# Patch embedding, gated attention and grouped-expert mixture layer with anchor experts

A Trainium2 kernel in raw Bass, and a series of changes to it. Each change is traced through the code, then its result is given.

The kernel embeds 1184 tokens in 11 tiles, runs attention in six blocks, and routes each token to six of 32 experts and one of 16 anchors. Token rows are scattered into one list per expert or anchor in `rows_d`, and `dve` computes a table that gives each of 112 tiles its list rows and weight columns, and the A and X tiles their output slot. For each tile `sp` loads rows into `G`, `pe` transposes and multiplies, `act` and `dve` copy, activate and weigh, and `pool` scatters the results by row number into `sums_d`. The full tiles' results `Y` and the final `parts` overlay columns of `W`. Counting semaphores such as `T_ps`, `U_ps`, `D_ps`, `meta_ok`, `acc_ok` and the `sent_` family order the engines, and at the end `sp` loads seven rows per token, which `dve` adds to `h`.

## The inputs

The reference program's inputs, by name, type and shape:

~~~text
x: float32 [32, 3, 96, 96]
cls_tok: float32 [1, 1, 256]
L0_tok_W: float32 [256, 768]
L0_tok_b: float32 [256]
L0_tok_pos_embd: float32 [1, 36, 256]
L0_attn_Wq: float32 [256, 256]
L0_attn_Wk: float32 [256, 256]
L0_attn_Wv: float32 [256, 256]
L0_attn_Wo: float32 [256, 256]
L0_attn_Wg1: float32 [256, 16]
L0_attn_Wg2: float32 [16, 256]
L0_attn_ln_w: float32 [256]
L0_attn_ln_b: float32 [256]
L0_ffn_gate_weight: float32 [32, 256]
L0_ffn_gate_bias: float32 [32]
L0_ffn_w_gate: float32 [32, 256, 128]
L0_ffn_w_up: float32 [32, 256, 128]
L0_ffn_w_down: float32 [32, 128, 256]
L0_ffn_shared_w_gate: float32 [256, 128]
L0_ffn_shared_w_up: float32 [256, 128]
L0_ffn_shared_w_down: float32 [128, 256]
L0_ffn_anchor_w_gate: float32 [16, 256, 64]
L0_ffn_anchor_w_up: float32 [16, 256, 64]
L0_ffn_anchor_w_down: float32 [16, 64, 256]
~~~

## The kernel

This version passes the check below. Parts that the changes do not touch are left out, as marked.

~~~python
from contextlib import ExitStack
import numpy as np
import concourse.bass as bass
from concourse import mybir
F32 = mybir.dt.float32
I32 = mybir.dt.int32
U32 = mybir.dt.uint32
ALU = mybir.AluOpType
ACT = mybir.ActivationFunctionType
AX = mybir.AxisListType
P = 128
D = 256
KC = D // P
IMAGES, PATCHES = 32, 36
SEQ = PATCHES + 1
TOKENS = IMAGES * SEQ
PC = 3 * 16 * 16 // P
HEADS, HD = 16, 16
TT = 3 * SEQ
TP = 112
TILES = [TT] * (IMAGES // 3) + [IMAGES % 3 * SEQ]
NT = len(TILES)
BLOCKS = [[0, 1], [2, 3], [4, 5], [6, 7], [8, 9], [10]]
NB = len(BLOCKS)
BT = 2 * TT
SIZES = [sum(TILES[t] for t in tiles) for tiles in BLOCKS]
FIRST = [tiles[0] * TT for tiles in BLOCKS]
STRIPS = P // 32
PAIRS = HEADS // 2
EPS = 1e-5
EXPERTS, GROUPS, TOPK = 32, 4, 6
GE = EXPERTS // GROUPS
ANCHORS = 16
LISTS = EXPERTS + ANCHORS
CHOICES = TOPK + 1
RANKED = EXPERTS + 2
TAKEN = 2.0 ** 100
ROUTED_SCALE, ANCHOR_ALPHA = 0.2, 0.1
HIDDEN, ANCHOR_HIDDEN = P, P // 2
UP_COLS, ANCHOR_UP_COLS = KC * 2 * HIDDEN, KC * 2 * ANCHOR_HIDDEN
WX, ANCHOR_WX = UP_COLS + D, ANCHOR_UP_COLS + D
ANCHOR_COLS = ANCHORS * ANCHOR_WX
W_COLS = EXPERTS * WX + ANCHOR_COLS
LIST_ROWS = TOKENS
DUMMY_ROW = P + LISTS * LIST_ROWS
ALPHA_COL = D + EXPERTS
TO_ROW = EXPERTS + 1
ROW = ALPHA_COL + 1 + TO_ROW
SUM_ROWS = NT * TP
OWN_ROWS = CHOICES * NT
SPARE_ROW = TP * OWN_ROWS + 8
ROWS_PACKED = -(-TOKENS * TOPK // P)
LAST_FILLED = TOKENS * TOPK % P
FULL = -(-(TOKENS * TOPK - EXPERTS * (P - 1)) // P)
MIXED = ROWS_PACKED - FULL
EXTRAS = EXPERTS - 1
ANCHOR_PACKED = -(-TOKENS // P)
ANCHOR_TILES = ANCHOR_PACKED + ANCHORS - 1
KINDS = "A" * ANCHOR_TILES + "FFX" * 12 + "XM" * 6 + "XMM" * 13
XT = len(KINDS)
INDEX = [KINDS[:i].count(k) for i, k in enumerate(KINDS)]
TILE_AXIS, EXTRA_AXIS = 1000, 2000
RING = D + 1
GB = 6
PL = 3 * EXPERTS + ANCHORS
def routed(i):
    return KINDS[i] != "A"
def summed(i):
    return KINDS[i] != "F"
def sums_before(i):
    return sum(summed(k) for k in range(i))
def copied_by_act(i):
    return KINDS[i] != "F"
def copies_before(i):
    return sum(copied_by_act(k) == copied_by_act(i) for k in range(i))
def number_of(i):
    return {"A": 0, "F": TILE_AXIS, "M": TILE_AXIS + FULL, "X": EXTRA_AXIS}[KINDS[i]] + INDEX[i]
FIRST_ROUTED = ANCHOR_TILES
EARLY_COLS = 19482
TRI4 = 3 * LISTS
SMALL = TRI4 + 23
PIECES = [[(0, 4), (4, 8), (8, NT)]] * (CHOICES - 1) + [[(0, 4), (4, 7), (7, 9), (9, 10), (10, NT)]]
assert KINDS.count("F") == FULL and KINDS.count("M") == MIXED and KINDS.count("X") == EXTRAS
assert all(KINDS[:i].count("X") >= min(EXTRAS, INDEX[i] + 1) for i in range(XT) if KINDS[i] == "M")
assert FULL * D <= ANCHOR_COLS and XT <= P
LATE_PIECES = 10
BIG = 3.0e38
def build(nc, pt, wt, posr, brow, wqkv, wo, wg1, wg2, lnwb, gwt, gbias, sgu, sd, wx,
          ident_c, cmask_c, turn_c, parity_c, cs_c, before_c, small_c, out):
    with ExitStack() as ctx:
        def sb(name, shape, dt=F32):
            return ctx.enter_context(nc.sbuf_tensor(name, shape, dt))
        def sem(name):
            return ctx.enter_context(nc.semaphore(name))
        W = sb("W", [P, W_COLS])
# ... lines 96 to 156 left out
        padrow = dense(ROW)
        mixed = spent[:, 0:MIXED * RING]
        mixed_rows = mixed.bitcast(I32)
        ident = sb("ident", [P, P])
        turn = sb("turn", [P, P])
        parity = sb("parity", [P, 2])
        ones = sb("ones", [P, P])
        small = sb("small", [P, SMALL])
        of_lists = small[:, 0:3 * LISTS].rearrange("p (q l) -> p q l", q=3)
        iota_a, base0, tri4 = small[:, LISTS:LISTS + ANCHORS], small[:, 2 * LISTS:3 * LISTS], small[:, TRI4:TRI4 + 16]
        pcol, number, of_number, tile_number, spare_row, last_tile, first_w = (small[:, TRI4 + 16 + q:TRI4 + 17 + q]
                                                                                  for q in range(7))
        ring = sb("ring", [P, ANCHOR_PACKED * RING])
        h = sb("h", [P, NT, D])
        ring_rows = ring[:, :].bitcast(I32)
        token_row = sb("token_row", [P, 2, NT], I32)
        to_rows = sb("to_rows", [P, NT])
        spare = sb("spare", [P, 2])
        e_sb = sb("e_sb", [P, 2 * HEADS * TT])
        energy = e_sb[:, :].rearrange("p (u h t) -> p u h t", u=2, h=HEADS)
        stats = sb("stats", [P, 2, 6])
# ... lines 178 to 195 left out
        chosen = sb("chosen", [P, 2, LISTS])
        base = sb("base", [P, LISTS])
        warm = sb("warm", [P, 1])
        least = sb("least", [P, 2 * GROUPS])
# ... lines 200 to 208 left out
        def later(n):
            v = e_sb[:, at[0]:at[0] + n]
            at[0] += n
            assert at[0] <= 2 * HEADS * TT
            return v
        G = later(GB * ROW).rearrange("p (u r) -> p u r", u=GB)
        GT = later(2 * D).rearrange("p (u k s) -> p u k s", u=2, k=KC)
        S = later(2 * P).rearrange("p (u s) -> p u s", u=2)
        H = later(2 * P).rearrange("p (u s) -> p u s", u=2)
# ... lines 218 to 220 left out
        UPW = sb("UPW", [P, 2, UP_COLS])
        wcol = sb("wcol", [P, XT])
        tok_full = sb("tok_full", [P, FULL], I32)
        Y = W[:, 0:FULL * D].rearrange("p (f d) -> p f d", d=D)
        parts = W[0:TP, 0:CHOICES * NT * D].rearrange("p (c t d) -> p c t d", c=CHOICES, t=NT)
        B = [ctx.enter_context(nc.psum_tensor(f"B{i}", [P, 512], F32)) for i in range(8)]
        rows_d = nc.dram_tensor("rows_d", [DUMMY_ROW + 2 * P, ROW], F32).ap()
        sums_d = nc.dram_tensor("sums_d", [SPARE_ROW + P, D], F32).ap()
# ... lines 229 to 249 left out
        T_ps, U_ps, silu_ok, H_ok, upw_ok, D_ps, Y_ok = (
            sem("T_ps"), sem("U_ps"), sem("silu_ok"), sem("H_ok"), sem("upw_ok"), sem("D_ps"), sem("Y_ok"))
        meta_ok, acc_ok, ring_ok, ids_ok, spared = sem("meta_ok"), sem("acc_ok"), sem("ring_ok"), sem("ids_ok"), sem("spared")
        sent_anchor, sent_full, sent_mixed = sem("sent_anchor"), sem("sent_full"), sem("sent_mixed")
        fin_ld = [[sem(f"fin_ld{c}_{q}") for q in range(len(PIECES[c]))] for c in range(CHOICES)]
        fin_ok, out_st = sem("fin_ok"), sem("out_st")
        block = ctx.enter_context(nc.Block())
        def entry(engine, q, i, top):
            return nc.values_load(table[0:1, q, bass.ds(i, 1)], engines=(engine,), min_val=0, max_val=top,
                                  skip_runtime_bounds_check_because="the table is computed within these bounds")
        def patch_view(b):
            lo = PC * FIRST[b]
            return patches[:, lo:lo + PC * SIZES[b]].rearrange("p (c t) -> p c t", c=PC)
        def load_chunk(eng, c):
            n = SIZES[0]
            eng.dma_start(w_patch[:, c, :], wt[:, c, :]).then_inc(chunk[c], 16)
            eng.dma_start(patches[:, c * n:(c + 1) * n], pt[:, c * n:(c + 1) * n]).then_inc(chunk[c], 16)
        def stage(j):
            return tuple(b if 0 <= b < NB else None for b in (j + 1, j, j - 1, j - 2))
        def up_bank(b):
            return B[0] if b < 2 else B[4 + b % 2]
        def down_bank(b):
            return B[0] if b < 3 else B[7] if b == 3 else up_bank(b)
        def within(b, t):
            return t - BLOCKS[b][0], (t - BLOCKS[b][0]) * TT
        @block.sync
        def _(sp):
# ... lines 277 to 280 left out
            for dst, src in ((w_g1, wg1), (w_g2, wg2)):
                sp.dma_start(dst[:, :], src).then_inc(ld["gates"], 16)
            for dst, src in ((ident, ident_c), (small, small_c)):
                sp.dma_start(dst[:, :], src).then_inc(ld["consts"], 16)
            def load_patches(b):
                lo = PC * FIRST[b]
                sp.dma_start(patches[:, lo:lo + PC * SIZES[b]], pt[:, lo:lo + PC * SIZES[b]]).then_inc(ld[f"patch{b}"], 16)
            load_patches(1)
            sp.dma_start(w_qkv[:, :, :], wqkv).then_inc(ld["consts"], 16)
# ... lines 290 to 297 left out
                load_patches(b)
            sp.wait_ge(ini, 6)
            of_list = rows_d[0:LISTS * LIST_ROWS, :].rearrange("(l r) n -> r l n", r=LIST_ROWS)
            for half in range(2):
                sp.dma_start(of_list[half * P:(half + 1) * P, :, :],
                             padrow[:, :].unsqueeze(1).to_broadcast([P, LISTS, ROW])).then_inc(empty, 16)
            sp.dma_start(W[:, 0:late[0]], wx[:, 0:late[0]]).then_inc(ld["lists"], 16)
            for half in range(2):
                sp.dma_start(rows_d[DUMMY_ROW + half * P:DUMMY_ROW + (half + 1) * P, :], padrow[:, :]).then_inc(ini_d, 16)
            of_choice = sums_d[1:1 + TP * OWN_ROWS, :].rearrange("(p c t) d -> p c t d", c=CHOICES, t=NT)
            n = TILES[-1]
            sp.dma_start(of_choice[n:TP, :, NT - 1, :], padrow[n:TP, 0:D].unsqueeze(1).to_broadcast([TP - n, CHOICES, D])).then_inc(ini_d, 16)
            sp.dma_start(of_choice[TT:TP, :, 0:NT - 1, :].rearrange("p c t d -> p c (t d)"),
                         h[TT:TP, 0:NT - 1, :].rearrange("p t d -> p (t d)").unsqueeze(1)
                         .to_broadcast([TP - TT, CHOICES, (NT - 1) * D])).then_inc(ini_d, 16)
            sp.wait_ge(h_emb, NB)
            sp.dma_start(W[:, late[0]:late[1]], wx[:, late[0]:late[1]]).then_inc(ld["late0"], 16)
            sp.wait_ge(h2_ok, NT)
            for p in range(LATE_PIECES):
                width = -(-(late[2] - late[1]) // LATE_PIECES)
                lo = late[1] + p * width
                hi = min(lo + width, late[2])
                sp.dma_start(W[:, lo:hi], wx[:, lo:hi]).then_inc(ld["late1"], 16)
            sp.wait_ge(scat_anchor, 16 * NT)
            sp.wait_ge(ini_d, 16 * 4)
            sp.wait_ge(table_ok, 1)
            sp.wait_ge(av_ps, NT)
            def load_rows(i):
                if i == FIRST_ROUTED:
                    sp.wait_ge(scat, 16 * NT * TOPK)
                if i >= GB:
                    sp.wait_ge(T_ps, i - GB + 1)
                    sp.wait_ge(meta_ok, i - GB + 1)
                row = entry(mybir.EngineType.SP, 1, i, DUMMY_ROW + P)
                sp.dma_start(G[:, i % GB, :], rows_d[bass.ds(row, P), :]).then_inc(g_ld[i % GB], 16)
            def load_part(c):
                k = c + 1 if c < TOPK else 0
                for q, (lo, hi) in enumerate(PIECES[k]):
                    sp.dma_start(parts[:, k, lo:hi, :], of_choice[:, c, lo:hi, :]).then_inc(fin_ld[k][q], 16)
            for i in range(XT):
                load_rows(i)
                if i == XT - 16:
                    sp.wait_ge(sent_anchor, 16 * ANCHOR_PACKED)
                    sp.wait_ge(sent_full, 16 * FULL)
                    load_part(TOPK)
            sp.wait_ge(D_ps, XT)
            sp.wait_ge(sent_mixed, 16 * MIXED)
            for c in range(TOPK):
                load_part(c)
            out_v = out.rearrange("(p t) n -> p t n", t=NT)
            for q, (lo, hi) in enumerate(PIECES[-1]):
                sp.wait_ge(fin_ok, q + 1)
                sp.dma_start(out_v[:, lo:hi, :], h[0:TP, lo:hi, :]).then_inc(out_st, 16)
            sp.wait_ge(out_st, 16 * len(PIECES[-1]))
        @block.gpsimd
        def _(pool):
            pool.memset(ones[:, :], 1.0).then_inc(ini, 1)
            pool.memset(padrow[:, :], 0.0).then_inc(ini, 1)
            pool.memset(xrow[:, :, ALPHA_COL:ALPHA_COL + 1], ANCHOR_ALPHA)
            pool.iota(token_row[:, 0, :], pattern=[[1, NT]], base=1 - NT, channel_multiplier=OWN_ROWS)
            pool.iota(token_row[:, 1, :], pattern=[[1, NT]], base=1 + TOPK * NT, channel_multiplier=OWN_ROWS).then_inc(ids_ok, 1)
            pool.wait_ge(ids_ok, 1)
            pool.tensor_copy(to_rows[:, :], token_row[:, 0, :]).then_inc(ini, 1)
            pool.tensor_copy(xrow[:, :, ROW - 1], token_row[:, 1, :]).then_inc(ini, 1)
            pool.memset(h[:, :, :], 0.0).then_inc(ini, 1)
            pool.memset(v_pad[:, :, :, :], 0.0).then_inc(ini, 1)
            pool.memset(ring[:, :], 0.0).then_inc(ring_ok, 1)
            pool.wait_ge(ini, 6)
            pool.wait_ge(empty, 32)
            def scatter(t, choices, done):
                n = TILES[t]
                for j in choices:
                    pool.indirect_dma_start(rows_d, bass.IndirectOffsetOnAxis(ap=slot[0:n, t, j:j + 1], axis=0),
                                            xrow[0:n, t, :], None).then_inc(done, 16)
            for b, tiles in enumerate(BLOCKS[:-2]):
                pool.wait_ge(slot_ok, b + 1)
                for t in tiles:
                    scatter(t, [0], scat_anchor)
                for t in tiles:
                    scatter(t, range(1, CHOICES), scat)
            pool.wait_ge(slot_ok, NB - 1)
            for t in BLOCKS[-2]:
                scatter(t, [0], scat_anchor)
            scatter(NT - 3, [1], scat)
            pool.wait_ge(slot_ok, NB)
            scatter(NT - 1, [0], scat_anchor)
            for t in range(NT - 3, NT):
                scatter(t, range(2 if t == NT - 3 else 1, CHOICES), scat)
            pool.wait_ge(hs_ok, NB)
            pool.memset(spent[:, 0:until_scattered], 0.0).then_inc(mixed_zero, 1)
            pool.wait_ge(scat_anchor, 16 * NT)
            pool.wait_ge(scat, 16 * NT * TOPK)
            pool.wait_ge(ini_d, 16 * 4)
            pool.memset(spent[:, until_scattered:MIXED * RING], 0.0).then_inc(mixed_zero, 1)
            def send(rows, src, done):
                pool.indirect_dma_start(sums_d, bass.IndirectOffsetOnAxis(ap=rows, axis=0), src, None).then_inc(done, 16)
            for t in range(ANCHOR_PACKED):
                pool.wait_ge(acc_ok, min(t + ANCHORS, ANCHOR_TILES))
                if t == ANCHOR_PACKED - 1:
                    pool.wait_ge(spared, 1)
                send(ring_rows[:, t * RING + D:(t + 1) * RING], ring[:, t * RING:t * RING + D], sent_anchor)
            for i in range(FIRST_ROUTED, XT):
                k = INDEX[i]
                if KINDS[i] == "F":
                    pool.wait_ge(Y_ok, k + 1)
                    send(tok_full[:, k:k + 1], Y[:, k, :], sent_full)
                if KINDS[i] == "M":
                    pool.wait_ge(acc_ok, sums_before(i) + 1)
                    if k == MIXED - 1:
                        pool.wait_ge(spared, 2)
                    send(mixed_rows[:, k * RING + D:(k + 1) * RING], mixed[:, k * RING:k * RING + D], sent_mixed)
        @block.tensor
        def _(pe):
            def embed(b, i, lo=0, hi=PC):
                t, at = BLOCKS[b][i], i * TT
                if b and lo == 0:
# ... lines 414 to 498 left out
            def stay_busy(n, bank, w):
                for _ in range(n):
                    pe.matmul(B[bank][:, 0:D], w[:, 0, 0:P], w[:, 0, :], start=True, stop=True)
# ... lines 502 to 593 left out
            def slot_bounds():
                pe.wait_ge(edges_ok, 1)
                pe.matmul(B[1][:, 0:2 * P], ones[:, :], edges[:, :, :].rearrange("p a b -> p (a b)"),
                          start=True, stop=True).then_inc(table_ps, 1)
# ... lines 598 to 698 left out
            def down_weights(i):
                size, at = (WX, UP_COLS) if routed(i) else (ANCHOR_WX, ANCHOR_UP_COLS)
                e = entry(mybir.EngineType.PE, 0, i, (W_COLS if routed(i) else ANCHOR_COLS) - size)
                return W[:, bass.ds(e, size)][:, at:at + D]
# ... lines 703 to 732 left out
            def fold_bias():
                act.wait_ge(fold_ps, 1)
                act.copy(bias_o[:, :], B[3][:, 0:D]).then_inc(bias_ok, 1)
            def normal(dst, src, t, b, w, done):
                n, i = TILES[t], t - BLOCKS[b][0]
                act.activation(dst, src, ACT.Identity, scale=nwt[0:n, 1, w, i:i + 1], bias=nwt[0:n, 3, w, i:i + 1]).then_inc(done, 1)
            def two_chunks(bank, n):
                return bank[:, 0:KC * BT].rearrange("p (k t) -> p k t", k=KC)[:, :, 0:n]
            def first_norm(b):
                act.wait_ge(ln_ok, b + 1)
                for t in BLOCKS[b]:
                    normal(xn[0:TILES[t], t - BLOCKS[b][0], :], h[0:TILES[t], t, :], t, b, 2, xn_ok)
            def normed_copy(b):
                act.wait_ge(xnT_ps, b + 1)
                act.copy(xnT[:, :, 0:SIZES[b]], two_chunks(B[1], SIZES[b])).then_inc(xnT_ok, 1)
# ... lines 748 to 758 left out
            def gate_tanh(b):
                act.wait_ge(gate_ps, b + 1)
                act.activation(gate_th[:, :, 0:SIZES[b]], two_chunks(B[2], SIZES[b]), ACT.Tanh, scale=0.5).then_inc(gate_ok, 1)
# ... lines 762 to 767 left out
            def squares(b):
                act.wait_ge(og_ok, b + 1)
                act.activation(og_sq[:, :, 0:SIZES[b]], og[:, :, 0:SIZES[b]], ACT.Square).then_inc(sq_ok, 1)
            def second_norm(b):
                act.wait_ge(ln_ok, b + 3)
                for t in BLOCKS[b]:
                    normal(xrow[0:TILES[t], t, 0:D], h[0:TILES[t], t, :], t, b, 1, x2_ok)
            def second_copy(b):
                act.wait_ge(x2T_ps, b + 1)
                act.copy(x2T[:, :, FIRST[b]:FIRST[b] + SIZES[b]], two_chunks(B[1], SIZES[b])).then_inc(x2T_ok, 1)
# ... lines 778 to 825 left out
            def copy_up(i):
                size, n = (WX, UP_COLS) if routed(i) else (ANCHOR_WX, ANCHOR_UP_COLS)
                e = entry(mybir.EngineType.Activation, 0, i, (W_COLS if routed(i) else ANCHOR_COLS) - size)
                act.copy(UPW[:, i % 2, 0:n], W[:, bass.ds(e, size)][:, 0:n]).then_inc(upw_ok, 1)
            def turned_copy(i):
                act.wait_ge(T_ps, i + 1)
                act.copy(GT[:, i % 2, :, :].rearrange("p k s -> p (k s)"), B[i % 2][:, 0:D]).then_inc(gt_by[True], 1)
            def hidden_silu(i):
                n = HIDDEN if routed(i) else ANCHOR_HIDDEN
                act.wait_ge(U_ps, i + 1)
                act.activation(S[0:n, i % 2, :], B[2 + i % 2][0:n, 0:P], ACT.Silu).then_inc(silu_ok, 1)
            def weigh(i):
                act.wait_ge(D_ps, i + 1)
                act.wait_ge(meta_ok, i + 1)
                act.activation(Y[:, INDEX[i], :], B[6 + i % 2][:, 0:D], ACT.Copy, scale=wcol[:, i:i + 1]).then_inc(Y_ok, 1)
# ... lines 841 to 858 left out
        def _(dve):
            count = [0]
            def mark(ins):
                count[0] += 1
                ins.then_inc(dchain, 1)
                return count[0]
            def until(n):
                dve.wait_ge(dchain, n)
            def step(ins):
                until(mark(ins))
# ... lines 869 to 877 left out
            def first_guess(w0, w1):
                return mark(dve.scalar_tensor_tensor(nwt_i[:, 1, w0:w1, :], nwt_i[:, 0, w0:w1, :], -0.5, magic[:, w0:w1, :],
                                                     ALU.mult, ALU.add))
            def root_square(w0, w1):
                y = nwt[:, 1, w0:w1, :]
                return mark(dve.scalar_tensor_tensor(nwt[:, 2, w0:w1, :], y, -0.5, y, ALU.mult, ALU.mult))
            def root_times(w0, w1):
                a = nwt[:, 2, w0:w1, :]
                return mark(dve.tensor_tensor(a, a, nwt[:, 0, w0:w1, :], ALU.mult))
            def root_better(w0, w1):
                y = nwt[:, 1, w0:w1, :]
                return mark(dve.scalar_tensor_tensor(y, nwt[:, 2, w0:w1, :], 1.5, y, ALU.add, ALU.mult))
# ... lines 890 to 903 left out
            def choose_eight(b):
                k, n = len(BLOCKS[b]), TT
                s, sct = sig[0:n, 0:k, :], sc[0:n, 0:k, 0:EXPERTS]
                g0, g1, g2 = (gs[0:n, q, 0:GROUPS * k] for q in range(3))
                pair = [n, k, GROUPS, GROUPS]
                g0_t, g2_t = (g.rearrange("p (k g) -> p k g", k=k) for g in (g0, g2))
                ahead, tie = cmp[0:n, 0, 0:k], cmp[0:n, 1, 0:k]
                dve.wait_ge(rt_ok, b + 1)
                step(dve.tensor_tensor(sct, s, bias_rt[0:n, :].unsqueeze(1).to_broadcast([n, k, EXPERTS]), ALU.add))
                for g in range(GROUPS * k):
                    lo = g % GROUPS * GE
                    m = dve.max(top8[0:n, g, :], sc[0:n, g // GROUPS, lo:lo + GE])
                step(m)
                step(dve.tensor_tensor(g0, top8[0:n, 0:GROUPS * k, 0], top8[0:n, 0:GROUPS * k, 1], ALU.add))
                others, own = g0_t.unsqueeze(2).to_broadcast(pair), g0_t.unsqueeze(3).to_broadcast(pair)
                dve.tensor_tensor(ahead, others, own, ALU.is_gt)
                step(dve.tensor_tensor(tie, others, own, ALU.is_equal))
                step(dve.tensor_tensor(tie, tie, tri4[0:n, :].rearrange("p (a b) -> p a b", a=GROUPS)
                                       .unsqueeze(1).to_broadcast(pair), ALU.mult))
                step(dve.tensor_tensor(ahead, ahead, tie, ALU.add))
                step(dve.reduce_sum(g1.rearrange("p (k g) -> p k g", k=k), ahead, axis=AX.X))
                step(dve.scalar_tensor_tensor(g2, g1, 2.0, least[0:n, 0:GROUPS * k], ALU.is_ge, ALU.mult))
                by_group = sct.rearrange("p k (g e) -> p k g e", g=GROUPS)
                step(dve.tensor_tensor(by_group, by_group, g2_t.unsqueeze(3).to_broadcast([n, k, GROUPS, GE]), ALU.add))
                for u in range(k):
                    m = dve.max(tv[0:n, u, :], sc[0:n, u, :])
                step(m)
# ... lines 931 to 942 left out
            def anchor_number(b):
                k, n = len(BLOCKS[b]), TT
                return mark(dve.tensor_copy(group_of[0:n, 0:k], ai[0:n, 0:k]))
# ... lines 946 to 955 left out
            def weight_sums(b):
                t0, k, n = BLOCKS[b][0], len(BLOCKS[b]), TT
                return mark(dve.reduce_sum(wsum[0:n, 0, 0:k], xrow[0:n, t0:t0 + k, D:D + EXPERTS], axis=AX.X))
            def guarded_sums(b):
                k, n = len(BLOCKS[b]), TT
                return mark(dve.scalar_tensor_tensor(wsum[0:n, 0, 0:k], wsum[0:n, 0, 0:k], 1e-20, fifth[0:n, 0:k], ALU.add, ALU.mult))
            def sum_inverse(b):
                k, n = len(BLOCKS[b]), TT
                return mark(dve.reciprocal(wsum[0:n, 1, 0:k], wsum[0:n, 0, 0:k]))
# ... lines 965 to 968 left out
                                  ALU.mult).then_inc(ch_done, 1)
            def order_choices(b):
                t0, n = BLOCKS[b][0], TT
                for u in range(len(BLOCKS[b])):
                    dve.tensor_tensor_scan(xrow[0:n, t0 + u, ALPHA_COL + 1:ALPHA_COL + TO_ROW], ones[0:n, 0:EXPERTS],
                                           chosen[0:n, u, 0:EXPERTS], 0.0, ALU.mult, ALU.add)
            def choice_rows(b):
                t0, k, n = BLOCKS[b][0], len(BLOCKS[b]), TT
                to = xrow[0:n, t0:t0 + k, ALPHA_COL + 1:ALPHA_COL + TO_ROW]
                dve.scalar_tensor_tensor(to, to, float(NT),
                                         to_rows[0:n, t0:t0 + k].unsqueeze(2).to_broadcast([n, k, EXPERTS]), ALU.mult, ALU.add)
            def choose(b):
                choose_eight(b)
                until(sweep(b))
                until(take_experts(b))
                until(anchor_number(b))
                take_anchors(b)
                here = raw_weights(b)
                order_choices(b)
                until(here)
                until(weight_sums(b))
                here = guarded_sums(b)
                choice_rows(b)
                until(here)
                until(sum_inverse(b))
                weights(b)
                dve.wait_ge(ch_done, b + 1)
# ... lines 996 to 1067 left out
            def of_images(ap, b, c):
                return ap.rearrange("p c (i s) -> p c i s", s=SEQ), [P, c, SIZES[b] // SEQ, SEQ]
# ... lines 1070 to 1106 left out
            def negative_square(b):
                k = len(BLOCKS[b])
                return mark(dve.scalar_tensor_tensor(nwt[:, 2, 0, 0:k], mv[:, 0, 0:k, 0], -1.0, mv[:, 0, 0:k, 0], ALU.mult, ALU.mult))
            def row_variance(b):
                k = len(BLOCKS[b])
                return mark(dve.scalar_tensor_tensor(nwt[:, 0, 0, 0:k], mv[:, 0, 0:k, 1], 4 * EPS, nwt[:, 2, 0, 0:k], ALU.add, ALU.add))
# ... lines 1113 to 1201 left out
            E = EXPERTS
# ... lines 1203 to 1215 left out
            R, M, X, A = (slice(q * E, q * E + (E if q < 3 else ANCHORS)) for q in range(4))
            LR, LA = slice(0, E), slice(E, LISTS)
            ones_of = ones[:, 0:E]
            def pack(q):
                return tcol[:, q:q + 1]
            (weight_c, row_c, at_c, place_c, w_c, col_c, base_c, lo_c, count_c, behind_c, tile_c, used_c, early_c, hi_c,
             shift_c, from_c, to_c, first_c, last_c, t_c) = (pack(q) for q in range(20))
            dve.scalar_tensor_tensor(total, base[:, LR], -1.0, base0[:, LR], ALU.add, ALU.subtract)
            step(dve.scalar_tensor_tensor(held[:, LA], base[:, LA], -1.0, base0[:, LA], ALU.add, ALU.subtract))
            dve.tensor_scalar(whole[:, 0:E], total, 1.0, None, ALU.mult)
            step(dve.tensor_tensor_scan(end[:, LA], ones[:, 0:ANCHORS], held[:, LA], 0.0, ALU.mult, ALU.add))
            dve.tensor_scalar(whole[:, 0:E], whole[:, 0:E], 7, None, ALU.logical_shift_right)
            step(dve.tensor_tensor(begin[:, LA], end[:, LA], held[:, LA], ALU.subtract))
            step(dve.tensor_copy(full, whole[:, 0:E]))
            dve.scalar_tensor_tensor(held[:, LR], full, -float(P), total, ALU.mult, ALU.add)
            step(dve.tensor_tensor_scan(ends[:, R], ones_of, full, float(TILE_AXIS), ALU.mult, ALU.add))
            dve.tensor_copy(first_c, ends[:, E - 1:E])
            dve.tensor_scalar(some, held, 0.0, None, ALU.is_gt)
            dve.tensor_tensor(starts[:, R], ends[:, R], full, ALU.subtract)
            step(dve.tensor_tensor_scan(end[:, LR], ones_of, held[:, LR], 0.0, ALU.mult, ALU.add))
            dve.tensor_scalar(rounded, end[:, LR], end[:, E - 1:E], float(P - LAST_FILLED), ALU.is_equal, ALU.mult)
            dve.tensor_copy(whole[:, E - 1:LISTS - 1], begin[:, LA])
            dve.tensor_scalar(whole[:, LISTS:LISTS + ANCHORS], end[:, LA], float(P - 1), None, ALU.add)
            step(dve.tensor_tensor(begin[:, LR], end[:, LR], held[:, LR], ALU.subtract))
            step(dve.tensor_tensor(rounded, rounded, end[:, LR], ALU.add))
            dve.tensor_copy(whole[:, 0:E - 1], rounded[:, 0:E - 1])
            step(dve.tensor_copy(whole[:, LISTS - 1:LISTS], rounded[:, E - 1:E]))
# ... lines 1243 to 1249 left out
            dve.tensor_tensor(new[:, 1:LISTS], lead[:, 1:LISTS], lead[:, 0:LISTS - 1], ALU.is_equal)
            dve.scalar_tensor_tensor(away, lead, -float(P), begin, ALU.mult, ALU.add)
            dve.scalar_tensor_tensor(over, of_tile, -float(P), rounded, ALU.mult, ALU.add)
            dve.tensor_tensor(span, span, lead[:, LA], ALU.subtract)
            dve.tensor_scalar(starts[:, M], lead[:, LR], first_c, None, ALU.add)
            step(dve.tensor_scalar(ends[:, M], of_tile, first_c, None, ALU.add))
            dve.scalar_tensor_tensor(own[:, LR], new[:, LR], -1.0, away[:, LR], ALU.add, ALU.mult)
            dve.scalar_tensor_tensor(own[:, LA], new[:, LA], -1.0, away[:, LA], ALU.add, ALU.mult)
            dve.scalar_tensor_tensor(over, over, 0.0, some[:, LR], ALU.is_gt, ALU.mult)
            step(dve.tensor_tensor(span, span, some[:, LA], ALU.mult))
            dve.tensor_tensor_scan(shifted[:, M], new[:, LR], own[:, LR], 0.0, ALU.mult, ALU.add)
            dve.tensor_tensor_scan(shifted[:, X], new[:, LR], own[:, LR], 0.0, ALU.mult, ALU.add)
            dve.tensor_tensor_scan(shifted[:, A], new[:, LA], own[:, LA], 0.0, ALU.mult, ALU.add)
            dve.tensor_tensor_scan(ends[:, X], ones_of, over, float(EXTRA_AXIS), ALU.mult, ALU.add)
            step(dve.tensor_tensor_scan(ends[:, A], ones[:, 0:ANCHORS], span, 0.0, ALU.mult, ALU.add))
            dve.tensor_tensor(starts[:, X], ends[:, X], over, ALU.subtract)
            step(dve.tensor_tensor(starts[:, A], ends[:, A], span, ALU.subtract))
            dve.memset(shifted[:, R], 0.0)
            dve.memset(slot_tile[:, 0:2 * E], 0.0)
            dve.tensor_tensor(slot_tile[:, A], lead[:, LA], starts[:, A], ALU.subtract)
            dve.tensor_scalar(slot_tile[:, X], ends[:, M], -float(TILE_AXIS + FULL), None, ALU.add)
            dve.scalar_tensor_tensor(offset[:, R], starts[:, R], float(P), held[:, LR], ALU.mult, ALU.subtract)
            dve.tensor_scalar(t_c, first_c, float(P), None, ALU.mult)
            dve.scalar_tensor_tensor(offset[:, X], of_tile, -float(P), begin[:, LR], ALU.mult, ALU.add)
            dve.tensor_copy(many[:, R], total)
            dve.tensor_copy(many[:, M], held[:, LR])
            dve.tensor_copy(many[:, X], held[:, LR])
            dve.tensor_copy(many[:, A], held[:, LA])
            step(dve.tensor_scalar(mine, ends, number, None, ALU.is_gt))
            dve.tensor_scalar(offset[:, M], begin[:, LR], t_c, None, ALU.add)
            dve.scalar_tensor_tensor(offset[:, A], slot_tile[:, A], -float(P), begin[:, LA], ALU.mult, ALU.add)
            step(dve.scalar_tensor_tensor(mine, starts, number, mine, ALU.is_le, ALU.mult))
            dve.tensor_tensor(own[:, LR], mine[:, R], mine[:, M], ALU.add)
            dve.tensor_copy(own[:, LA], mine[:, A])
            dve.reduce_sum(used_c, mine, axis=AX.X)
            step(dve.tensor_tensor(facts, facts, mine.unsqueeze(1).to_broadcast([P, 4, PL]), ALU.mult))
            dve.tensor_tensor(own[:, LR], own[:, LR], mine[:, X], ALU.add)
            step(dve.reduce_sum(tcol[:, 7:11], facts, axis=AX.X))
            dve.tensor_tensor(lo_c, lo_c, of_number, ALU.add)
            step(dve.tensor_tensor(picked, of_lists, own.unsqueeze(1).to_broadcast([P, 3, LISTS]), ALU.mult))
            dve.scalar_tensor_tensor(hi_c, lo_c, 1.0, count_c, ALU.mult, ALU.add)
            dve.tensor_scalar(early_c, lo_c, 0.0, None, ALU.is_lt)
            dve.scalar_tensor_tensor(tile_c, tile_c, tile_number, used_c, ALU.add, ALU.mult)
            step(dve.reduce_sum(tcol[:, 4:7], picked, axis=AX.X))
            dve.tensor_scalar(hi_c, hi_c, float(P), None, ALU.min)
            dve.tensor_scalar(place_c, tile_c, last_tile, float(RING), ALU.add, ALU.mult)
            dve.tensor_scalar(used_c, used_c, -float(DUMMY_ROW + P), float(DUMMY_ROW + P), ALU.mult, ALU.add)
            step(dve.tensor_scalar(weight_c, w_c, first_w, None, ALU.add))
            step(dve.scalar_tensor_tensor(shift_c, hi_c, -1.0, behind_c, ALU.mult, ALU.subtract))
            dve.tensor_scalar(at_c, col_c, float(D), None, ALU.add)
            step(dve.scalar_tensor_tensor(shift_c, shift_c, float(P), early_c, ALU.add, ALU.mult))
            dve.tensor_tensor(base_c, base_c, used_c, ALU.add)
            step(dve.tensor_tensor(shift_c, shift_c, behind_c, ALU.add))
            dve.scalar_tensor_tensor(from_c, lo_c, 0.0, shift_c, ALU.max, ALU.add)
            dve.tensor_tensor(to_c, hi_c, shift_c, ALU.add)
            step(dve.tensor_tensor(t_c, lo_c, shift_c, ALU.add))
            dve.tensor_tensor(row_c, base_c, t_c, ALU.subtract).then_inc(cols_ok, 1)
            dve.tensor_scalar(edges[:, 0, :], ident[:, :], from_c, None, ALU.mult)
            dve.tensor_scalar(edges[:, 1, :], ident[:, :], to_c, None, ALU.mult).then_inc(edges_ok, 1)
# ... lines 1309 to 1313 left out
            dve.wait_ge(table_ps, 2)
            step(dve.tensor_scalar(edges[:, :, :].rearrange("p a b -> p (a b)"), B[1][:, 0:2 * P], pcol, None, ALU.is_gt))
            step(dve.tensor_tensor(valid[:, :], edges[:, 1, :], edges[:, 0, :], ALU.subtract))
            dve.memset(H_anchor[:, :, :], 0.0).then_inc(valid_ok, 1)
            shared_add(3)
# ... lines 1319 to 1323 left out
            def sum_tile(i):
                if KINDS[i] == "M":
                    k = INDEX[i] * RING
                    return mixed[:, k:k + D], mixed_rows[:, k + D:k + RING]
                top = (MIXED if routed(i) else ANCHOR_PACKED) * RING - RING
                k = entry(mybir.EngineType.DVE, 3, i, top)
                sums, rows = (mixed, mixed_rows) if routed(i) else (ring, ring_rows)
                return sums[:, bass.ds(k, D)], rows[:, bass.ds(k + D, 1)]
            tiles = {}
# ... lines 1333 to 1337 left out
            def take_columns(i, at):
                mask = valid[:, i:i + 1]
                dve.wait_ge(T_ps, i + 1)
                dve.tensor_tensor(wcol[:, i:i + 1], G[:, i % GB, bass.ds(at, 1)], mask, ALU.mult)
                to = G[:, i % GB, TO_ROW:ROW][:, bass.ds(at, 1)]
                if summed(i):
                    if KINDS[i] != "A" and INDEX[i] == 0:
                        dve.wait_ge(mixed_zero, 2)
                    if i > 0:
                        dve.wait_ge(meta_ok, i)
                    rows = tiles[i][1]
                    dve.scalar_tensor_tensor(rows, to, mask, rows, ALU.mult, ALU.add).then_inc(meta_ok, 1)
                else:
                    dve.tensor_copy(tok_full[:, INDEX[i]:INDEX[i] + 1], to).then_inc(meta_ok, 1)
            def turned_copy(i):
                dve.wait_ge(U_ps, i - 1)
                dve.tensor_copy(GT[:, i % 2, :, :].rearrange("p k s -> p (k s)"), B[i % 2][:, 0:D]).then_inc(gt_by[False], 1)
            def accumulate(i):
                dve.wait_ge(D_ps, i + 1)
# ... lines 1357 to 1368 left out
            def spare_slots(rows):
                step(dve.tensor_scalar(spare[:, 0:1], rows, 0.0, spare_row, ALU.is_equal, ALU.mult))
                dve.tensor_tensor(rows, spare[:, 0:1], rows, ALU.add).then_inc(spared, 1)
# ... lines 1372 to 1374 left out
            for i in range(XT):
# ... lines 1376 to 1384 left out
                if i == FIRST_ROUTED:
                    dve.wait_ge(meta_ok, FIRST_ROUTED)
                    spare_slots(ring_rows[:, ANCHOR_PACKED * RING - 1:ANCHOR_PACKED * RING])
            accumulate(XT - 1)
            spare_slots(mixed_rows[:, MIXED * RING - 1:MIXED * RING])
            for c in range(CHOICES):
                for q, (lo, hi) in enumerate(PIECES[c]):
                    dve.wait_ge(fin_ld[c][q], 16)
                    m = dve.tensor_tensor(h[0:TP, lo:hi, :], h[0:TP, lo:hi, :], parts[:, c, lo:hi, :], ALU.add)
                    if c == CHOICES - 1:
                        m.then_inc(fin_ok, 1)
                if c < CHOICES - 1:
                    step(m)
def host_layout(a):
    f = {k: np.asarray(v) for k, v in a.items()}
    def chunks(m):
        return m.reshape(-1, P, m.shape[-1]).transpose(1, 0, 2)
# ... lines 1402 to 1418 left out
    return dict(
        pt=np.concatenate([by_chunk[:, :, lo:lo + n].reshape(P, -1) for lo, n in zip(FIRST, SIZES)], 1), wt=chunks(f["L0_tok_W"].T),
        posr=np.tile(pos, (3, 1)), brow=np.tile(bias, (3, 1)),
        wqkv=chunks(np.concatenate([wq, wk, wv], 1)), wo=chunks(f["L0_attn_Wo"]), wg1=f["L0_attn_Wg1"].T,
        wg2=f["L0_attn_Wg2"], lnwb=chunks(np.stack([f["L0_attn_ln_w"], f["L0_attn_ln_b"]], 1)),
        gwt=chunks(f["L0_ffn_gate_weight"].T), gbias=np.tile(f["L0_ffn_gate_bias"], (P, 1)),
        sgu=chunks(np.concatenate([f["L0_ffn_shared_w_gate"], f["L0_ffn_shared_w_up"]], 1)),
        sd=f["L0_ffn_shared_w_down"], wx=wx)
def constants():
    tok = np.arange(TT)
    img, pos = tok // SEQ, tok % SEQ
    causal = ((img[:, None] == img[None]) & (pos[None] >= pos[:, None])).astype(np.float32)
    inv = (1.0 / np.float32(10000.0) ** (np.arange(0, HD, 2, dtype=np.float32) / np.float32(HD))).astype(np.float32)
    ang = np.arange(SEQ).astype(np.float32)[:, None] * inv[None]
    cos, sin = np.cos(ang).T, np.sin(ang).T
    cs = np.stack([np.concatenate([cos, cos], 0), np.concatenate([-sin, sin], 0)], 1)
    cs = np.tile(cs, (P // HD, 1, 1))
    row = np.arange(P)
    turn = (row[:, None] == (row[None] ^ (HD // 2))).astype(np.float32)
    parity = (row[:, None] // HD % 2 == np.arange(2)[None]).astype(np.float32)
    before = np.triu(np.ones((P, P), np.float32), 1)
    small = np.zeros((P, SMALL), np.float32)
    small[:, 0:LISTS] = [e * WX if e < EXPERTS else (e - EXPERTS) * ANCHOR_WX for e in range(LISTS)]
    small[:, LISTS:2 * LISTS] = np.minimum(np.arange(LISTS), EXPERTS)
    small[:, 2 * LISTS:3 * LISTS] = P + np.arange(LISTS) * LIST_ROWS
    small[:, TRI4:TRI4 + 16] = np.tril(np.ones((GROUPS, GROUPS)), -1).ravel()
    small[:, TRI4 + 16] = row
    number = np.array([number_of(i) if i < XT else -1 for i in row], np.float32)
    small[:, TRI4 + 17] = number
    small[:, TRI4 + 18] = [0 if i >= XT or KINDS[i] == "X" else -P * number[i] for i in row]
    last = np.array([ANCHOR_PACKED - 1 if i < XT and KINDS[i] == "A" else MIXED - 1 for i in row], np.float32)
    small[:, TRI4 + 19] = [(number[i] if i < XT and KINDS[i] == "A" else 0) - last[i] for i in row]
    small[:, TRI4 + 21] = last
    small[:, TRI4 + 20] = SPARE_ROW + row
    small[:, TRI4 + 22] = [ANCHOR_COLS if i < XT and KINDS[i] != "A" else 0 for i in row]
    return dict(ident_c=np.eye(P, dtype=np.float32), cmask_c=causal, turn_c=turn, parity_c=parity, cs_c=cs.astype(np.float32),
                before_c=before, small_c=small)
def kernel(**inputs):
    import concourse.bacc as bacc
    from concourse.bass_utils import run_bass_kernel_spmd
    nc = bacc.Bacc("TRN2", target_bir_lowering=False, num_devices=1)
    arrays, args = {}, {}
    for name, a in {**host_layout(inputs), **constants()}.items():
        a = np.ascontiguousarray(a)
        arrays[f"in_{name}"] = a
        args[name] = nc.dram_tensor(f"in_{name}", a.shape, mybir.dt.from_np(a.dtype), kind="ExternalInput").ap()
    out = nc.dram_tensor("out_h", (SUM_ROWS, D), F32, kind="ExternalOutput").ap()
    build(nc, **args, out=out)
    r = run_bass_kernel_spmd(nc, [arrays], core_ids=[0])
    rows = r.results[0]["out_h"].reshape(TP, NT, D)[:TT].transpose(1, 0, 2).reshape(NT * TT, D)
    return rows[:TOKENS].reshape(IMAGES, SEQ, D)
~~~

## The check

Each version is built for the chip and then run in the instruction-level simulator with its race detector on. The run must end, and the outputs must be finite and agree with the reference within bounds. A version can fail by a data race (a PSUM bank conflict among them), a semaphore race, a deadlock, NaN or inf, wrong values, a read of memory that it has not written, or a refusal by the build. The simulator fills memory that was never written with NaN and refuses most reads of bytes that still belong to an earlier tile.

## Change 1, to the kernel above

~~~diff
--- before.py
+++ after.py
@@ -47,8 +47,8 @@
 TO_ROW = EXPERTS + 1
 ROW = ALPHA_COL + 1 + TO_ROW
 SUM_ROWS = NT * TP
-OWN_ROWS = CHOICES * NT
-SPARE_ROW = TP * OWN_ROWS + 8
+CHOICE_ROWS = SUM_ROWS + 8
+SPARE_ROW = CHOICES * CHOICE_ROWS
 ROWS_PACKED = -(-TOKENS * TOPK // P)
 LAST_FILLED = TOKENS * TOPK % P
 FULL = -(-(TOKENS * TOPK - EXPERTS * (P - 1)) // P)
@@ -304,7 +304,8 @@
             sp.dma_start(W[:, 0:late[0]], wx[:, 0:late[0]]).then_inc(ld["lists"], 16)
             for half in range(2):
                 sp.dma_start(rows_d[DUMMY_ROW + half * P:DUMMY_ROW + (half + 1) * P, :], padrow[:, :]).then_inc(ini_d, 16)
-            of_choice = sums_d[1:1 + TP * OWN_ROWS, :].rearrange("(p c t) d -> p c t d", c=CHOICES, t=NT)
+            of_choice = sums_d[0:SPARE_ROW, :].rearrange("(c r) d -> r c d", r=CHOICE_ROWS)[1:SUM_ROWS + 1, :, :]
+            of_choice = of_choice.rearrange("(p t) c d -> p c t d", t=NT)
             n = TILES[-1]
             sp.dma_start(of_choice[n:TP, :, NT - 1, :], padrow[n:TP, 0:D].unsqueeze(1).to_broadcast([TP - n, CHOICES, D])).then_inc(ini_d, 16)
             sp.dma_start(of_choice[TT:TP, :, 0:NT - 1, :].rearrange("p c t d -> p c (t d)"),
@@ -354,8 +355,8 @@
             pool.memset(ones[:, :], 1.0).then_inc(ini, 1)
             pool.memset(padrow[:, :], 0.0).then_inc(ini, 1)
             pool.memset(xrow[:, :, ALPHA_COL:ALPHA_COL + 1], ANCHOR_ALPHA)
-            pool.iota(token_row[:, 0, :], pattern=[[1, NT]], base=1 - NT, channel_multiplier=OWN_ROWS)
-            pool.iota(token_row[:, 1, :], pattern=[[1, NT]], base=1 + TOPK * NT, channel_multiplier=OWN_ROWS).then_inc(ids_ok, 1)
+            pool.iota(token_row[:, 0, :], pattern=[[1, NT]], base=1 - CHOICE_ROWS, channel_multiplier=NT)
+            pool.iota(token_row[:, 1, :], pattern=[[1, NT]], base=1 + TOPK * CHOICE_ROWS, channel_multiplier=NT).then_inc(ids_ok, 1)
             pool.wait_ge(ids_ok, 1)
             pool.tensor_copy(to_rows[:, :], token_row[:, 0, :]).then_inc(ini, 1)
             pool.tensor_copy(xrow[:, :, ROW - 1], token_row[:, 1, :]).then_inc(ini, 1)
@@ -975,7 +976,7 @@
             def choice_rows(b):
                 t0, k, n = BLOCKS[b][0], len(BLOCKS[b]), TT
                 to = xrow[0:n, t0:t0 + k, ALPHA_COL + 1:ALPHA_COL + TO_ROW]
-                dve.scalar_tensor_tensor(to, to, float(NT),
+                dve.scalar_tensor_tensor(to, to, float(CHOICE_ROWS),
                                          to_rows[0:n, t0:t0 + k].unsqueeze(2).to_broadcast([n, k, EXPERTS]), ALU.mult, ALU.add)
             def choose(b):
                 choose_eight(b)
~~~

The change reorders `sums_d` from partition-major to choice-major rows, with `CHOICE_ROWS` rows per choice, and moves `of_choice`, `token_row`, `choice_rows` and `SPARE_ROW` to match. Two things are to be checked: whether the row numbers built from `token_row` and `choice_rows` name the same `sums_d` rows that `of_choice` reads, and whether every row that `load_part` reads is scattered or zero-filled first.

`of_choice` takes `sums_d[0:8680]` as 7 choices of `CHOICE_ROWS` = 1240 rows, keeps rows 1 to 1232 of each and splits them by `t=NT`, so entry (p, c, t) is row 1240c + 1 + 11p + t. The first iota gives 1 - 1240 + 11p + t. `order_choices` leaves a running count r, 1 to 6 at a token's chosen experts, and `choice_rows` turns it into 1240(r - 1) + 1 + 11p + t, which is entry (p, r - 1, t). The second iota gives 1 + 6 * 1240 + 11p + t, entry (p, 6, t). Writers and reader name the same rows.

Each choice is read as 112 * 11 = 1232 rows. Tokens fill 10 * 111 + 74 = 1184. The zero fills cover partitions 74 to 111 at t = 10 and partition 111 at t = 0 to 9, 38 + 10 = 48 rows. Empty slots go to 8680 through 8807, past `of_choice` and inside the 8808 rows. `sp` waits for `ini_d` 64, `sent_anchor` 160 and `sent_full` 384 before `load_part(TOPK)`, and `sent_mixed` 512 before the other six. No row is read unwritten.

Verdict: it passes the check.

Result: the version passed the check.

## Change 2, on top of change 1

This one passes the check and is taken as given; a later change starts from it.

~~~diff
--- before.py
+++ after.py
@@ -70,7 +70,7 @@
 def sums_before(i):
     return sum(summed(k) for k in range(i))
 def copied_by_act(i):
-    return KINDS[i] != "F"
+    return KINDS[i] == "A"
 def copies_before(i):
     return sum(copied_by_act(k) == copied_by_act(i) for k in range(i))
 def number_of(i):
@@ -332,9 +332,10 @@
                 row = entry(mybir.EngineType.SP, 1, i, DUMMY_ROW + P)
                 sp.dma_start(G[:, i % GB, :], rows_d[bass.ds(row, P), :]).then_inc(g_ld[i % GB], 16)
             def load_part(c):
+                by_partition = sums_d[c * CHOICE_ROWS + 1:c * CHOICE_ROWS + 1 + SUM_ROWS, :].rearrange("(p t) n -> p t n", t=NT)
                 k = c + 1 if c < TOPK else 0
                 for q, (lo, hi) in enumerate(PIECES[k]):
-                    sp.dma_start(parts[:, k, lo:hi, :], of_choice[:, c, lo:hi, :]).then_inc(fin_ld[k][q], 16)
+                    sp.dma_start(parts[:, k, lo:hi, :], by_partition[:, lo:hi, :]).then_inc(fin_ld[k][q], 16)
             for i in range(XT):
                 load_rows(i)
                 if i == XT - 16:
~~~

## Change 3, on top of change 2

~~~diff
--- before.py
+++ after.py
@@ -70,7 +70,7 @@
 def sums_before(i):
     return sum(summed(k) for k in range(i))
 def copied_by_act(i):
-    return KINDS[i] == "A"
+    return KINDS[i] != "F"
 def copies_before(i):
     return sum(copied_by_act(k) == copied_by_act(i) for k in range(i))
 def number_of(i):
@@ -78,7 +78,7 @@
 FIRST_ROUTED = ANCHOR_TILES
 EARLY_COLS = 19482
 TRI4 = 3 * LISTS
-SMALL = TRI4 + 23
+SMALL = TRI4 + 21
 PIECES = [[(0, 4), (4, 8), (8, NT)]] * (CHOICES - 1) + [[(0, 4), (4, 7), (7, 9), (9, 10), (10, NT)]]
 assert KINDS.count("F") == FULL and KINDS.count("M") == MIXED and KINDS.count("X") == EXTRAS
 assert all(KINDS[:i].count("X") >= min(EXTRAS, INDEX[i] + 1) for i in range(XT) if KINDS[i] == "M")
@@ -164,8 +164,7 @@
         small = sb("small", [P, SMALL])
         of_lists = small[:, 0:3 * LISTS].rearrange("p (q l) -> p q l", q=3)
         iota_a, base0, tri4 = small[:, LISTS:LISTS + ANCHORS], small[:, 2 * LISTS:3 * LISTS], small[:, TRI4:TRI4 + 16]
-        pcol, number, of_number, tile_number, spare_row, last_tile, first_w = (small[:, TRI4 + 16 + q:TRI4 + 17 + q]
-                                                                                  for q in range(7))
+        pcol, number, of_number, tile_number, spare_row = (small[:, TRI4 + 16 + q:TRI4 + 17 + q] for q in range(5))
         ring = sb("ring", [P, ANCHOR_PACKED * RING])
         h = sb("h", [P, NT, D])
         ring_rows = ring[:, :].bitcast(I32)
@@ -1270,7 +1269,7 @@
             dve.memset(slot_tile[:, 0:2 * E], 0.0)
             dve.tensor_tensor(slot_tile[:, A], lead[:, LA], starts[:, A], ALU.subtract)
             dve.tensor_scalar(slot_tile[:, X], ends[:, M], -float(TILE_AXIS + FULL), None, ALU.add)
-            dve.scalar_tensor_tensor(offset[:, R], starts[:, R], float(P), held[:, LR], ALU.mult, ALU.subtract)
+            dve.scalar_tensor_tensor(offset[:, R], starts[:, R], float(P), total, ALU.mult, ALU.subtract)
             dve.tensor_scalar(t_c, first_c, float(P), None, ALU.mult)
             dve.scalar_tensor_tensor(offset[:, X], of_tile, -float(P), begin[:, LR], ALU.mult, ALU.add)
             dve.tensor_copy(many[:, R], total)
@@ -1294,9 +1293,9 @@
             dve.scalar_tensor_tensor(tile_c, tile_c, tile_number, used_c, ALU.add, ALU.mult)
             step(dve.reduce_sum(tcol[:, 4:7], picked, axis=AX.X))
             dve.tensor_scalar(hi_c, hi_c, float(P), None, ALU.min)
-            dve.tensor_scalar(place_c, tile_c, last_tile, float(RING), ALU.add, ALU.mult)
+            dve.tensor_scalar(place_c, tile_c, float(RING), None, ALU.mult)
             dve.tensor_scalar(used_c, used_c, -float(DUMMY_ROW + P), float(DUMMY_ROW + P), ALU.mult, ALU.add)
-            step(dve.tensor_scalar(weight_c, w_c, first_w, None, ALU.add))
+            step(dve.tensor_copy(weight_c, w_c))
             step(dve.scalar_tensor_tensor(shift_c, hi_c, -1.0, behind_c, ALU.mult, ALU.subtract))
             dve.tensor_scalar(at_c, col_c, float(D), None, ALU.add)
             step(dve.scalar_tensor_tensor(shift_c, shift_c, float(P), early_c, ALU.add, ALU.mult))
@@ -1440,7 +1439,7 @@
     parity = (row[:, None] // HD % 2 == np.arange(2)[None]).astype(np.float32)
     before = np.triu(np.ones((P, P), np.float32), 1)
     small = np.zeros((P, SMALL), np.float32)
-    small[:, 0:LISTS] = [e * WX if e < EXPERTS else (e - EXPERTS) * ANCHOR_WX for e in range(LISTS)]
+    small[:, 0:LISTS] = [ANCHOR_COLS + e * WX if e < EXPERTS else (e - EXPERTS) * ANCHOR_WX for e in range(LISTS)]
     small[:, LISTS:2 * LISTS] = np.minimum(np.arange(LISTS), EXPERTS)
     small[:, 2 * LISTS:3 * LISTS] = P + np.arange(LISTS) * LIST_ROWS
     small[:, TRI4:TRI4 + 16] = np.tril(np.ones((GROUPS, GROUPS)), -1).ravel()
@@ -1448,11 +1447,8 @@
     number = np.array([number_of(i) if i < XT else -1 for i in row], np.float32)
     small[:, TRI4 + 17] = number
     small[:, TRI4 + 18] = [0 if i >= XT or KINDS[i] == "X" else -P * number[i] for i in row]
-    last = np.array([ANCHOR_PACKED - 1 if i < XT and KINDS[i] == "A" else MIXED - 1 for i in row], np.float32)
-    small[:, TRI4 + 19] = [(number[i] if i < XT and KINDS[i] == "A" else 0) - last[i] for i in row]
-    small[:, TRI4 + 21] = last
+    small[:, TRI4 + 19] = [number[i] if i < XT and KINDS[i] == "A" else 0 for i in row]
     small[:, TRI4 + 20] = SPARE_ROW + row
-    small[:, TRI4 + 22] = [ANCHOR_COLS if i < XT and KINDS[i] != "A" else 0 for i in row]
     return dict(ident_c=np.eye(P, dtype=np.float32), cmask_c=causal, turn_c=turn, parity_c=parity, cs_c=cs.astype(np.float32),
                 before_c=before, small_c=small)
 def kernel(**inputs):
~~~

The change returns X and M turned copies to `act`, folds `ANCHOR_COLS` into the weight starts, drops `last_tile` and `first_w`, and builds `offset[:, R]` from `total`. Two things are to be checked: whether `offset[:, R]` gives each full tile its own P list rows, all valid, and whether unused entries' `place_c` and `weight_c` avoid slots already sent and columns that `Y` or `parts` overlay.

`lo_c` is the picked `offset` plus `of_number`, so the j-th full tile of a list now has `lo_c` = -128j - total. `many[:, R]` is `total`, hence `hi_c` = -128j, `early_c` = 1 and, with `shifted[:, R]` zero, `shift_c` = 128j + 128. Then `from_c` = 128j + 128 and `to_c` = 128. Both exceed every `pcol`, so `valid` is 1 - 1 = 0. Every full tile is blank.

The 25 A entries are all used only if no anchor list is empty and no inner list end is a multiple of 128. A leftover entry has `used_c` 0, hence `place_c` 0, slot 0 of `ring`. `pool` sends slot 0 once `acc_ok` reaches 16. The leftovers are the last A tiles, and `take_columns` waits on `T_ps` and `meta_ok`, not on `sent_anchor`, before it rewrites slot 0's row column. The write races the send's read.

The leftover's mask is 0, so on a chip that write restores the same number; the blank tiles are wrong there too. A tiles precede every routed tile, so the race is met first.

Verdict: it fails with a data race.

Result: the version failed with a data race.

~~~text
RaceCondition: Single-core race (core 0)
WRITE(ring) without proper synchronization with prior op READ(ring) that updates sent_anchor to 16, but this WRITE only waited on sent_anchor >= 0.
Prior Instruction I-1514 :  PL DMACopy out=[dt.float32@sums_d_set:[[256, 8808], [1, 256]]] in=[dt.float32@ring_set:[[2570, 128], [1, 256]], dt.int32@ring_set+256:[[2570, 128], [1, 1]], R[Pool_last_index_1512]] queue=qPoolDynamic mode=Copy oob_is_err=True cce_op=AluOpType.bypass single_packet=False ant_dge_precooked=False  update:S[sent_anchor]+=16
[cut]
~~~

## Change 4, to the kernel above

~~~diff
--- before.py
+++ after.py
@@ -1294,7 +1294,7 @@
             dve.tensor_scalar(hi_c, hi_c, float(P), None, ALU.min)
             dve.tensor_scalar(place_c, tile_c, last_tile, float(RING), ALU.add, ALU.mult)
             dve.tensor_scalar(used_c, used_c, -float(DUMMY_ROW + P), float(DUMMY_ROW + P), ALU.mult, ALU.add)
-            step(dve.tensor_scalar(weight_c, w_c, first_w, None, ALU.add))
+            step(dve.tensor_copy(weight_c, w_c))
             step(dve.scalar_tensor_tensor(shift_c, hi_c, -1.0, behind_c, ALU.mult, ALU.subtract))
             dve.tensor_scalar(at_c, col_c, float(D), None, ALU.add)
             step(dve.scalar_tensor_tensor(shift_c, shift_c, float(P), early_c, ALU.add, ALU.mult))
~~~

The change computes `weight_c` as a plain copy of `w_c`, without adding `first_w`, and leaves the constants in `small` as they were. Two things are to be checked: whether a routed tile's `weight_c` still starts at its expert's own columns of `W`, and whether the columns that `copy_up` and `down_weights` then read are clear of those that `Y` and `parts` overwrite.

`small[:, 0:LISTS]` holds `e * WX` for expert e, 0 to 31 * 768 = 23808, and `(e - EXPERTS) * ANCHOR_WX` for the anchors, which fill columns 0 to 8191 of `W`. `w_c` is picked from these starts. Among the constants the offset `ANCHOR_COLS` = 8192 stands only in `first_w`, which no printed line now adds. Each routed tile therefore reads 8192 columns too low, and expert 0 reads columns of anchors 0 and 1.

`Y` overlays 24 * 256 = 6144 columns from 0, the span that experts 0 to 7 now read. Expert 0's `copy_up` reads `W[:, 0:512]`. For the first F tile, `weigh` writes `Y[:, 0, :]`, `W[:, 0:256]`, on `act`, after waits on `D_ps` and `meta_ok` that reach no further than the next tile's `copy_up`. With three full tiles in its list, expert 0 owns the next two F tiles as well. If the third tile's `copy_up` is queued ahead, neither wait covers its read; if behind, it reads `Y` in place of weights.

In the first case `weigh` overwrites `W` with nothing that proves the third tile's copy finished, a data race. The wrong weights would show only when outputs are compared, after the run.

Verdict: it fails with a data race.

Result: the version failed with a data race.

~~~text
RaceCondition: Single-core race (core 0)
WRITE(W) without proper synchronization with prior op READ(W) which is Activation instruction #210, but this WRITE is only synchronized with Activation instructions through #206.
Prior Instruction I-5424 : ACT TensorCopy out=[dt.float32@UPW_set:[[1024, 128], [1, 512]]] in=[dt.float32@W_set:R[Activation_tmp_5427][[32768, 128], [1, 512]]]  update:S[upw_ok]++1
Current Instruction I-5431 : ACT Activation wait:S[meta_ok]>=26 out=[dt.float32@W_set:[[32768, 128], [1, 256]]] in=[dt.float32@B7_set:[[512, 128], [1, 256]], 0, dt.float32@wcol_set+25:[[112, 128], [1, 1]], 0] func=ActivationFunctionType.Copy  update:S[Y_ok]++1
~~~
